# A change to a kernel

A Trainium2 kernel in raw Bass. Each change is traced through the code before it is run; then its result is given, and at the end why.

## The inputs

From the reference program:

~~~python
kernel_name = 'mk_early_fusion_d2_tok_img512_r4_6f2d3e'
~~~

The reference program's inputs, by name, type and shape:

~~~text
x: float32 [32, 1, 128, 128]
txt: float32 [32, 77, 128]
L0_tok_W1_w: float32 [128, 256]
L0_tok_W1_b: float32 [128]
L0_tok_W1_sw: float32 [128, 256]
L0_tok_W1_sb: float32 [128]
L0_tok_W2_w: float32 [128, 256]
L0_tok_W2_b: float32 [128]
L0_tok_W2_sw: float32 [128, 256]
L0_tok_W2_sb: float32 [128]
L0_tok_W3_w: float32 [128, 128]
L0_tok_W3_b: float32 [128]
L0_tok_eps_in1: float32 [256]
L0_tok_eps_out1: float32 [128]
L0_tok_eps_in2: float32 [256]
L0_tok_eps_out2: float32 [128]
L0_attn_w_qkv: float32 [384, 128]
L0_attn_w_proj: float32 [128, 128]
L0_attn_b_proj: float32 [128]
L0_ffn_gfc1_w: float32 [128, 128]
L0_ffn_gfc1_b: float32 [128]
L0_ffn_gfc2_w: float32 [8, 128]
L0_ffn_gfc2_b: float32 [8]
L0_ffn_W1: float32 [512, 128]
L0_ffn_b1: float32 [512]
L0_ffn_W2: float32 [128, 512]
L0_ffn_b2: float32 [128]
L0_ffn_ln_g: float32 [128]
L0_ffn_ln_b: float32 [128]
L0_ffn_tv_W1: float32 [8, 512, 128]
L0_ffn_tv_b1: float32 [8, 512]
L0_ffn_tv_W2: float32 [8, 128, 512]
L0_ffn_tv_b2: float32 [8, 128]
L0_ffn_tv_ln_g: float32 [8, 128]
L0_ffn_tv_ln_b: float32 [8, 128]
L1_attn_Wq: float32 [128, 128]
L1_attn_bq: float32 [128]
L1_attn_Wk: float32 [128, 128]
L1_attn_bk: float32 [128]
L1_attn_Wv: float32 [128, 128]
L1_attn_bv: float32 [128]
L1_attn_Wp: float32 [128, 128]
L1_attn_bp: float32 [128]
L1_ffn_gate_w: float32 [8, 128]
L1_ffn_biases: float32 [8]
L1_ffn_w1: float32 [8, 128, 256]
L1_ffn_w3: float32 [8, 128, 256]
L1_ffn_w2: float32 [8, 256, 128]
L1_ffn_sw1: float32 [128, 256]
L1_ffn_sw3: float32 [128, 256]
L1_ffn_sw2: float32 [256, 128]
~~~

## The kernel

This version passes the check below. Parts that the changes do not touch are left out, as marked.

~~~python
from contextlib import ExitStack
import concourse.bass as bass
from concourse import mybir
P = 128
B, NP_, NT, D = 32, 64, 77, 128
N = NP_ + NT
T = B * N
NTAIL = N - P
CH = 376
NCH = T // CH
SUB = 94
NSUB = CH // SUB
H, HD = 8, 16
KC = 40
HT = H * NTAIL
E = 8
F = 512
HID = 256
FW = F + 5
GB = 2 * N
LN_EPS = 1e-5
LN_MERGE = 0.03
BIG = 3.0e38
ALU = mybir.AluOpType
ACT = mybir.ActivationFunctionType
AX = mybir.AxisListType.X
F32 = mybir.dt.float32
F32R = mybir.dt.float32r
CONST = {}
# ... lines 30 to 35 left out
NCONST = _at
VECS = ["W1_b", "W1_sb", "W2_b", "W2_sb", "eps_out1", "eps_out2", "W3_b", "b_proj", "gfc1_b", "b2",
        "ln_g", "ln_b", "bq", "bk", "bv", "bp", "b1n", "b2n", "eo1", "eo2", "lng", "lnb", "bpn",
        "eps", "tmp0", "tmp1"]
VEC = {n: i for i, n in enumerate(VECS)}
SLOT = {n: i for i, n in enumerate(["W3", "gfc1", "proj", "v0", "Wq", "Wk", "Wv", "Wp",
                                    "n1a", "n1b", "n2a", "n2b", "gfc2", "gate", "tvg", "tvs"])}
UN = 2 * (E + 1)
ORDER = [E] + list(range(E))
PHASES = ["ln1", "attn0", "ln2", "ffn", "lnf", "lna", "attn1", "lnm", "moe"]
NORMS = ["ln1", "ln2", "lnf", "lna", "lnm"]
def is_known(u):
    return isinstance(u, int)
def reuse(eng, sem, u, depth):
    if is_known(u):
        if u >= depth:
            eng.wait_ge(sem, u - depth + 1)
    else:
        eng.wait_ge(sem, u - depth + 1)
def reuse3(eng, sem, u):
    if not is_known(u) or u >= 2:
        eng.wait_ge(sem, u * 3 - 3)
def run_steps(eng, units, lag, body, head):
    total = units + lag
    rounds = (units - head) // 2
    for t in range(head):
        body(t, t % 2)
    with eng.Fori(0, rounds) as i:
        for r in range(2):
            body(i * 2 + (head + r), r)
    for t in range(head + 2 * rounds, total):
        body(t, t % 2)
def live(t, k, units):
    return not is_known(t) or 0 <= t - k < units
def early_fusion(nc, x, txt, tok, attn0, ffn, attn1, moe, const, out, stop=99):
    with ExitStack() as ctx:
        def sb(name, shape, dt=F32, scope=None):
            return (scope or ctx).enter_context(nc.sbuf_tensor(name, shape, dt))
        sems = {}
        def S(name):
            if name not in sems:
                sems[name] = ctx.enter_context(nc.semaphore(name))
            return sems[name]
        ps = [ctx.enter_context(nc.psum_tensor(f"ps{i}", [P, 512], F32)) for i in range(2)]
        ps3a = ctx.enter_context(nc.psum_tensor("ps3a", [P, 3, 512], F32))
        ps3b = ctx.enter_context(nc.psum_tensor("ps3b", [P, 3, 512], F32))
        bank = [ps[0][:, :], ps[1][:, :]] + [ps3a[:, i, :] for i in range(3)] + [ps3b[:, i, :] for i in range(3)]
        hT = sb("hT", [P, T])
        xn = sb("xn", [P, T])
# ... lines 85 to 91 left out
        def C(name, rows=P):
            a, n = CONST[name]
            return cst[0:rows, a:a + n]
        def V(name, rows=P):
            return vec[0:rows, VEC[name]:VEC[name] + 1]
        def W(name):
            return wT[:, SLOT[name], :]
        used = [0]
        def take(n):
            a = used[0]
            used[0] += n
            assert used[0] <= arena.shape[1], used[0]
            return arena[:, a:a + n]
# ... lines 105 to 107 left out
        xT = take(2 * 2048).rearrange("p (k n) -> p k n", k=2)
# ... lines 109 to 138 left out
        wparts = sb("wparts", [P, 2, 3 * (E + 1) * HID], F32R)
        ln_late = sb("ln_late", [P, 4, CH])
        middle = ctx.enter_context(ExitStack())
        wraw_e = sb("wraw_e", [P, 3 * (E + 1) * HID], scope=middle)
# ... lines 143 to 186 left out
        m_o = sb("m_o", [P, NSUB, D])
        def expert(part, kind, e, k):
            at = (kind * (E + 1) + e) * HID + k * P
            return wparts[:, part, at:at + P]
        def chunk(buf, c, n=CH):
            return buf[:, bass.ds(c * n, n)]
        def sample(buf, b):
            return buf[:, bass.ds(b * N, N)]
        def meet(eng, phase):
            eng.drain().then_inc(S("phases_met"), 1)
            eng.wait_ge(S("phases_met"), 5 * (PHASES.index(phase) + 1))
        def merged_dst(w, c, s):
            if w == 0:
                return w1m[:, :, 0:F].rearrange("p b (j g) -> p g j b", j=8)[:, bass.ds(c * 8 + 2 * s, 2)]
            v = w2m[:, :, :].rearrange("p b (k j g) -> p g k j b", k=4, j=8)
            return v[:, bass.ds(c * 2 + s // 2, 1), 2 * (s % 2):2 * (s % 2) + 2].rearrange("p a k j b -> p (a k) j b")
        def gate_hidden(t):
            return hbuf[:, t % 4 // 2, 2 * (t % 2):2 * (t % 2) + 2, :]
        def merged_bias(b, k):
            return w1m[:, bass.ds(b, 1), F + k]
# ... lines 207 to 219 left out
        X0, X1, TEXT = range(0, 6), range(6, 12), range(12, 20)
        block = ctx.enter_context(nc.Block())
        @block.sync
        def _(sp):
# ... lines 224 to 245 left out
            for k in range(2):
                sp.dma_start(wqk[:, k, :], attn0["w_qkv"][128 * k:128 * k + 128]).then_inc(S("vec_in"), 16)
            for n, a in {"b_proj": attn0["b_proj"], "gfc1_b": ffn["gfc1_b"], "b2": ffn["b2"], "ln_g": ffn["ln_g"],
                         "ln_b": ffn["ln_b"], "bq": attn1["bq"], "bk": attn1["bk"], "bv": attn1["bv"], "bp": attn1["bp"]}.items():
                sp.dma_start(V(n), a.unsqueeze(1)).then_inc(S("vec_in"), 16)
            sp.dma_start(cst[0:KC, first:], const[0:KC, first:]).then_inc(S("select_in"), 16)
            sp.dma_start(tvb[0:E, 0:F], ffn["tv_b1"]).then_inc(S("tvb_in"), 16)
            sp.dma_start(tvb[0:E, F:F + D], ffn["tv_b2"]).then_inc(S("tvb_in"), 16)
            sp.dma_start(tvb[E:E + 1, 0:F], ffn["b1"].unsqueeze(0)).then_inc(S("tvb_in"), 16)
            sp.dma_start(tvb[E:E + 1, F:F + D], ffn["b2"].unsqueeze(0)).then_inc(S("tvb_in"), 16)
            sp.wait_ge(S("g9_ones"), 1)
            sp.dma_start(g9[0:E, B:B + 1], ffn["gfc2_b"].unsqueeze(1)).then_inc(S("g9_in"), 16)
            for ph in ("ln1", "attn0", "ln2", "ffn"):
                meet(sp, ph)
            for w, (tv, base) in enumerate((("tv_W1", "W1"), ("tv_W2", "W2")) if stop > 4 else ()):
                tvr = ffn[tv].rearrange("e (j g) c -> (e j) (g c)", j=8)
                bsr = ffn[base].rearrange("(j g) c -> j (g c)", j=8)
                def load(n, r):
                    if not (is_known(n) and n == 0):
                        sp.wait_ge(S("mg_mm"), n * 8 + (4 * r - 4))
                    at = (n * 2 + (r - 8 * w)) * 1024
                    sp.dma_start(tvc[0:64, r, :], tvr[:, bass.ds(at, 1024)]).then_inc(S(f"tv_in{r}"), 16)
                    sp.dma_start(tvc[64:72, r, :], bsr[:, bass.ds(at, 1024)]).then_inc(S(f"tv_in{r}"), 16)
                if w == 0:
                    load(0, 0)
                    load(0, 1)
                with sp.Fori(1 if w == 0 else 4, 4 if w == 0 else 8) as n:
                    for r in range(2):
                        load(n, r)
            meet(sp, "lnf")
            for i, (dst, src) in enumerate(((m_w1, "w1"), (m_w3, "w3"))):
                sp.dma_start(dst[:, 0:E, :], moe[src].rearrange("e d h -> d e h")).then_inc(S(f"moe_in{i}"), 16)
                sp.dma_start(dst[:, E, :], moe["s" + src]).then_inc(S(f"moe_in{i}"), 16)
            for k in range(2):
                sp.dma_start(m_w2[:, 0:E, k, :], moe["w2"].rearrange("e (k h) d -> k h e d", k=2)[k]).then_inc(S("moe_in2"), 16)
                sp.dma_start(m_w2[:, E, k, :], moe["sw2"].rearrange("(k h) d -> k h d", k=2)[k]).then_inc(S("moe_in2"), 16)
            meet(sp, "lna")
            for ph in ("attn1", "lnm"):
                meet(sp, ph)
            sp.dma_start(m_bias[0:SUB, :], moe["biases"].unsqueeze(0).to_broadcast([SUB, E])).then_inc(S("bias_in"), 16)
            meet(sp, "moe")
            o = out.rearrange("b n d -> (b n) d").rearrange("(c s p) d -> c p s d", s=NSUB, p=SUB)
            if stop > 8:
                sp.sem_inc(S("stored"), 16)
                with sp.Fori(0, NCH) as c:
                    sp.wait_ge(S("out_copied"), c + 1)
                    sp.dma_start(o[bass.ds(c, 1)].rearrange("a p s d -> (a p) s d"), m_o[0:SUB]).then_inc(S("stored"), 16)
                sp.wait_ge(S("stored"), 16 * (NCH + 1))
            else:
                for n, v in (("tvb_in", 64), ("g9_in", 16), ("moe_in0", 32), ("moe_in1", 32), ("moe_in2", 64), ("bias_in", 16), ("select_in", 16)):
                    sp.wait_ge(S(n), v)
                sp.dma_start(out.rearrange("b n d -> (b n d)").rearrange("(p t) -> p t", p=P), hT[:, :]).then_inc(S("stored"), 16)
                sp.wait_ge(S("stored"), 16)
        def route_pe(pe, t, done):
            if 0 <= t - 1 < NCH:
                pe.wait_ge(S("r_sc"), t)
                if t >= 2:
                    pe.wait_ge(S("r_s"), t - 1)
                for s in range(NSUB):
                    mm = pe.transpose(bank[7][0:SUB, s * E:(s + 1) * E], m_sc[0:E, (t - 1) % 2, s * SUB:(s + 1) * SUB], ident[0:E, 0:E])
                mm.then_inc(S("r_tr"), 1)
            if 0 <= t < NCH:
                pe.wait_ge(S("ln_out"), done + t + 1)
                pe.matmul(bank[6][0:E, 0:CH], W("gate")[:, 0:E], chunk(xn, t), start=True, stop=True).then_inc(S("r_mm"), 1)
        def route_act(act, t):
            if 0 <= t < NCH:
                act.wait_ge(S("r_mm"), t + 1)
                if t >= 2:
                    act.wait_ge(S("r_tr"), t - 1)
                act.copy(m_sc[0:E, t % 2, :], bank[6][0:E, 0:CH]).then_inc(S("r_sc"), 1)
        def route_dve(dve, t):
            if 0 <= t < NCH:
                dve.wait_ge(S("r_tr"), t + 1)
                dve.tensor_copy(m_s[0:SUB, t * NSUB:(t + 1) * NSUB, :], bank[7][0:SUB, 0:NSUB * E].rearrange("p (s e) -> p s e", e=E)).then_inc(S("r_s"), 1)
        def ln_pe(pe, name):
            done = NCH * NORMS.index(name)
            ln_a = ln_early if name in ("ln1", "ln2") else ln_late
            src = xn if name == "lnf" else hT
            def body(t, r):
                if live(t, 0, NCH):
                    if t >= 4:
                        pe.wait_ge(S("ln_out"), t + (done - 3))
                    pe.matmul(bank[r][:, 0:CH], C("centre"), chunk(src, t), start=True, stop=True).then_inc(S("ln_cen"), 1)
                if live(t, 2, NCH):
                    q = (r - 2) % 4
                    pe.wait_ge(S("ln_sq"), t + (done - 1))
                    if t >= 4:
                        pe.wait_ge(S("ln_var_read"), t + (done - 3))
                    pe.matmul(bank[4 + q % 2][:, 0:CH], C("average"), ln_a[:, q, :], start=True, stop=True).then_inc(S("ln_var"), 1)
            for t in range(NCH + 2):
                body(t, t % 4)
                if name == "lnm":
                    route_pe(pe, t - 4, done)
            if name == "lnm":
                for t in range(NCH - 2, NCH + 1):
                    route_pe(pe, t, done)
        def ln_act(act, name):
            done = NCH * NORMS.index(name)
            ln_a = ln_early if name in ("ln1", "ln2") else ln_late
            def body(t, r):
                if live(t, 0, NCH):
                    act.wait_ge(S("ln_cen"), t + (done + 1))
                    if t >= 4:
                        act.wait_ge(S("ln_out"), t + (done - 3))
                    act.activation(ln_a[:, r, :], bank[r][:, 0:CH], ACT.Square).then_inc(S("ln_sq"), 1)
                if live(t, 2, NCH):
                    q = (r - 2) % 4
                    act.wait_ge(S("ln_var"), t + (done - 1))
                    act.activation(ln_a[:, q, :], bank[4 + q % 2][:, 0:CH], ACT.Ln, bias=V("eps")).then_inc(S("ln_var_read"), 1)
                    act.wait_ge(S("ln_var_read"), t + (done - 1))
                    act.activation(ln_a[:, q, :], ln_a[:, q, :], ACT.Exp, scale=-0.5).then_inc(S("ln_rs"), 1)
            for t in range(NCH + 2):
                body(t, t % 4)
                if name == "lnm":
                    route_act(act, t - 4)
            if name == "lnm":
                for t in range(NCH - 2, NCH):
                    route_act(act, t)
        def ln_dve(dve, name):
            done = NCH * NORMS.index(name)
            ln_a = ln_early if name in ("ln1", "ln2") else ln_late
            def body(t, r):
                dve.wait_ge(S("ln_rs"), t + (done + 1))
                dve.tensor_tensor(chunk(xn, t), bank[r][:, 0:CH], ln_a[:, r, :], ALU.mult).then_inc(S("ln_out"), 1)
                if name == "lnf":
                    dve.wait_ge(S("ln_out"), t + (done + 1))
                    dve.tensor_scalar(chunk(xn, t), chunk(xn, t), V("lng"), V("lnb"), ALU.mult, ALU.add).then_inc(S("lnf_aff"), 1)
                    dve.wait_ge(S("lnf_aff"), t + 1)
                    dve.tensor_tensor(chunk(hT, t), chunk(hT, t), chunk(xn, t), ALU.add)
                if name == "lnm":
                    dve.wait_ge(S("ln_out"), t + (done + 1))
                    dve.tensor_copy(chunk(xh, t), chunk(xn, t)).then_inc(S("xh_ready"), 1)
            for t in range(NCH):
                body(t, t % 4)
                if name == "lnm":
                    route_dve(dve, t - 3)
            if name == "lnm":
                for t in range(NCH - 3, NCH):
                    route_dve(dve, t)
        @block.gpsimd
        def _(pool):
            pool.memset(V("eps"), LN_EPS).then_inc(S("eps_set"), 1)
            pool.memset(g9[:, B:B + 1], 1.0).then_inc(S("g9_ones"), 1)
            for c in range(4):
                pool.wait_ge(S("tok_n"), c + 1)
                pool.tensor_tensor(mish[:, c % 2, 4, :], mish[:, c % 2, 0, :], mish[:, c % 2, 2, :], ALU.mult).then_inc(S("tok_p"), 1)
            meet(pool, "ln1")
            pool.memset(tvc[64:P, :, :], 0.0).then_inc(S("tvc_zero"), 1)
            pool.memset(gblk[64:P, :, :], 0.0).then_inc(S("tvc_zero"), 1)
            meet(pool, "attn0")
            def stage0(t, r):
                reuse(pool, S("a_v_done"), t, 2)
                pool.tensor_copy(a_x[:, r, :], sample(xn, t)).then_inc(S("a_x_ready"), 1)
            if stop > 2:
                run_steps(pool, B, 0, stage0, 2)
            for ph in ("ln2", "ffn"):
                meet(pool, ph)
            if stop > 4:
                pool.wait_ge(S("mg_act"), 32)
                pool.wait_ge(S("mg_dve"), 32)
                def stage_w(t, r):
                    reuse(pool, S("f_y"), t, 2)
                    pool.tensor_copy(wst[:, r, F:2 * F], w2m[:, bass.ds(t, 1), :].rearrange("p a f -> p (a f)")).then_inc(S("f_w2"), 1)
                run_steps(pool, B, 0, stage_w, 2)
            meet(pool, "lnf")
            if stop > 6:
                pool.memset(b_v[:, :, :, :], 0.0).then_inc(S("b_v_zero"), 1)
            step = (E + 1) * HID
            for k in range(3):
                kind = slice(k * step, (k + 1) * step)
                pool.wait_ge(S(f"moe_in{k}"), 16 * (2 if k < 2 else 4))
                pool.tensor_copy(wparts[:, 0, kind], wraw_e[:, kind]).then_inc(S("w_high"), 1)
                pool.wait_ge(S("w_high"), k + 1)
                pool.tensor_tensor(wparts[:, 1, kind], wraw_e[:, kind], wparts[:, 0, kind].bitcast(F32), ALU.subtract)
            meet(pool, "lna")
            meet(pool, "attn1")
            def masked_keys(t, r):
                if live(t, 0, B):
                    pool.wait_ge(S("b_k_ready"), t + 1)
                    reuse3(pool, S("b_s_done"), t)
                    pool.tensor_tensor(b_km[:, r], b_k[:, r, :].unsqueeze(1).to_broadcast([P, H, N]),
                                       C("hmask").unsqueeze(2).to_broadcast([P, H, N]), ALU.mult).then_inc(S("b_km_ready"), 1)
                if live(t, 1, B):
                    q = (r - 1) % 2
                    reuse(pool, S("b_v_done"), t - 1, 2)
                    pool.tensor_copy(b_x[:, q, :], sample(xn, t - 1))
                    pool.tensor_copy(b_xt[:, q, :].rearrange("p (h n) -> p h n", h=H),
                                     xn[:, bass.ds((t - 1) * N + P, NTAIL)].unsqueeze(1).to_broadcast([P, H, NTAIL])).then_inc(S("b_x_ready"), 1)
            if stop > 6:
                run_steps(pool, B, 1, masked_keys, 4)
# ... lines 436 to 444 left out
                def low_parts(c):
                    for v in range(UN):
                        s = v % 3
                        pool.wait_ge(S("m_hi"), c * UN + (v + 1))
                        pool.tensor_tensor(m_hl[:, s, :], m_hf[:, s, :], m_hh[:, s, :].bitcast(F32), ALU.subtract).then_inc(S("m_lo"), 1)
# ... lines 450 to 453 left out
        def _(pe):
            pe.wait_ge(S("const_in"), 16)
            pe.wait_ge(S("psum_zero"), 8)
            def turn(units):
                sources = {"x0": ("xq_ready", 1), "x1": ("xq_ready", 2), "noisy": ("noisy", 2), "n0": ("nat_in", 16 * 12),
                           "n1": ("nat_in", 16 * 12), "text": ("txt_in", 16)}
                for u in units:
                    kind, srcs, _, rows = turns[u]
                    name, count = sources[kind]
                    pe.wait_ge(S(name), count)
                    if u >= 3:
                        pe.wait_ge(S("turned_out"), u - 2)
                    for i, (src, rows) in enumerate(srcs):
                        mm = pe.transpose(bank[5 + u % 3][:, i * rows:(i + 1) * rows], src, ident[0:rows, 0:rows])
                    mm.then_inc(S("turned"), 1)
            def gate_value(c):
                cols = slice(512 * c, 512 * c + 512)
                if c >= 2:
                    pe.wait_ge(S("tok_x"), c - 1)
                for j, n in enumerate(("n1", "n2")):
                    for k in range(2):
                        mm = pe.matmul(bank[2 * (c % 2) + j], W(n + "ab"[k]), xT[:, k, cols], start=k == 0, stop=k == 1)
                mm.then_inc(S("tok_g"), 1)
            def project(c):
                pe.wait_ge(S("tok_x"), c + 1)
                if c:
                    pe.wait_ge(S("tok_h"), c)
                pe.matmul(bank[4], W("W3"), tokx[:, c % 2, :], start=True, stop=True).then_inc(S("tok_y"), 1)
            turn(X0)
            pe.wait_ge(S("turned_out"), len(X0))
            gate_value(0)
            gate_value(1)
            turn(X1)
            pe.wait_ge(S("turned_out"), len(X0) + len(X1))
            project(0)
            gate_value(2)
            turn(TEXT[0:4])
            project(1)
            gate_value(3)
            turn(TEXT[4:8])
            project(2)
            pe.wait_ge(S("turned_out"), len(turns))
            pe.wait_ge(S("vec_in"), 16 * 11)
            pe.matmul(bank[5][:, 0:P], wqk[:, 0, :], wqk[:, 1, :], start=True, stop=True)
            pe.matmul(bank[5][:, P:2 * P], wN[:, SLOT["v0"], :], W("proj"), start=True, stop=True)
            pe.wait_ge(S("wp_scaled"), 1)
            pe.matmul(bank[5][:, 2 * P:2 * P + 1], W("Wp"), V("bv"), start=True, stop=True).then_inc(S("wprod"), 1)
            project(3)
            meet(pe, "ln1")
            if stop > 1:
                ln_pe(pe, "ln1")
            meet(pe, "attn0")
            def attn0_step(t, r):
                q = (r - 1) % 2
                if live(t, 0, B):
                    reuse(pe, S("a_u_ready"), t, 1)
                    pe.matmul(bank[0][:, 0:N], pq[:, 0, :], sample(xn, t), start=True, stop=True).then_inc(S("a_u_done"), 1)
                if live(t, 3, B):
                    pe.wait_ge(S("a_a_ready"), t - 2)
# ... lines 513 to 518 left out
                if live(t, 1, B):
# ... lines 520 to 522 left out
                    pe.matmul(sc[:, 0:N], a_u[:, q, 0:P], sample(xn, t - 1), start=True, stop=True)
                    pe.matmul(sc[0:NTAIL, N:2 * N], a_u[:, q, P:N], sample(xn, t - 1), start=True, stop=True, skip_group_check=True).then_inc(S("a_s_done"), 1)
                if live(t, 3, B):
                    pe.wait_ge(S("a_x_ready"), t - 2)
# ... lines 527 to 543 left out
            if stop > 4:
                for t in range(B // 2):
                    reuse(pe, S("gh_done"), t, 4)
                    pe.matmul(bank[t % 4][:, 0:GB], W("gfc1"), chunk(xn, t, GB), start=True, stop=True).then_inc(S("gh_mm"), 1)
                pe.wait_ge(S("gh_sum"), B // 2)
                pe.matmul(bank[4][0:E, 0:B], W("gfc2")[:, 0:E], ghm[:, :], start=True, stop=True).then_inc(S("g_mm"), 1)
# ... lines 550 to 552 left out
                for k in range(5):
                    mm = pe.matmul(bank[6][:, k * B:(k + 1) * B], tvb[:, k * P:(k + 1) * P], g9[:, 0:B], start=True, stop=True, skip_group_check=True)
                mm.then_inc(S("bm_mm"), 1)
                pe.wait_ge(S("gblk_ready"), 1)
                def merge(n, r):
                    pe.wait_ge(S(f"tv_in{r}"), n * 32 + 32)
                    for s in range(4):
                        if not (is_known(n) and n == 0):
                            pe.wait_ge(S("mg_act" if s % 2 == 0 else "mg_dve"), n * 4 + (2 * r + s // 2 - 3))
                        for k in range(2):
                            mm = pe.matmul(bank[4 * r + s][:, k * 256:(k + 1) * 256], tvc[:, r, (2 * s + k) * P:(2 * s + k + 1) * P],
                                           gblk[:, :, :].rearrange("p j b -> p (j b)"), start=True, stop=True, skip_group_check=True)
                        mm.then_inc(S("mg_mm"), 1)
                pe.wait_ge(S("bm_copied"), 1)
                for r in range(2):
# ... lines 568 to 573 left out
                def ffn_step(t, r):
                    if live(t, 0, B):
# ... lines 576 to 578 left out
                        for k in range(4):
                            mm = pe.matmul(bank[2 * r + k // 2][:, (k % 2) * N:(k % 2) * N + N], wst[:, r, k * P:(k + 1) * P],
                                           sample(xn, t), start=True, stop=True, skip_group_check=True)
                        mm.then_inc(S("f_mm"), 1)
                    if live(t, 1, B):
                        q = (r - 1) % 2
# ... lines 585 to 587 left out
                        reuse(pe, S("f_res"), t - 1, 2)
                        for k in range(4):
                            mm = pe.matmul(bank[4 + q][:, 0:N], wst[:, q, F + k * P:F + (k + 1) * P], hbuf[:, q, k, :],
                                           start=k == 0, stop=k == 3)
                        mm.then_inc(S("f_y"), 1)
                run_steps(pe, B, 1, ffn_step, 4)
            meet(pe, "lnf")
            if stop > 5:
                ln_pe(pe, "lnf")
            meet(pe, "lna")
            if stop > 6:
                ln_pe(pe, "lna")
            meet(pe, "attn1")
            def attn1_step(t, r):
                q = (r - 1) % 2
                if live(t, 0, B):
                    reuse(pe, S("b_vm_ready"), t - 2, 1)
                    if is_known(t) and 0 < t < 3:
                        pe.wait_ge(S("b_k_ready"), t)
                    xs = sample(xn, t)
                    pe.matmul(bank[0][:, 0:N], W("Wq"), xs, start=True, stop=True)
                    pe.matmul(bank[0][:, N:2 * N], W("Wk"), xs, start=True, stop=True, skip_group_check=True).then_inc(S("b_qk_done"), 1)
# ... lines 610 to 623 left out
                if live(t, 1, B):
                    pe.wait_ge(S("b_km_ready"), t)
                    pe.wait_ge(S("b_qm_ready"), t)
                    for g in range(3):
# ... lines 628 to 631 left out
                        if g == 2:
                            mm = pe.matmul(ps3a[0:HT, 2, 2 * N:3 * N], b_qm[:, q].rearrange("p h n -> p (h n)"), b_k[:, q, :], start=True, stop=True, skip_group_check=True)
                        mm.then_inc(S("b_s_done"), 1)
                if live(t, 2, B):
                    pe.wait_ge(S("b_x_ready"), t - 1)
                    pe.wait_ge(S("b_k_ready"), min(t + 1, B) if is_known(t) else t + 1)
                    pe.matmul(bank[0][:, 0:P], b_x[:, r, 0:P], W("Wv"), start=True, stop=True)
                    pe.matmul(bank[0][0:HT, P:2 * P], b_xt[:, r, :], W("Wv"),
# ... lines 640 to 654 left out
            if stop > 8:
                pe.wait_ge(S("comb"), 1)
                for c in range(NCH):
                    if c >= 8:
                        pe.wait_ge(S(f"ct{c % 2}"), c // 2 - 3)
                    for s in range(NSUB):
                        mm = pe.transpose(bank[c % 8][0:KC, s * SUB:(s + 1) * SUB], m_c40[0:SUB, c * NSUB + s, :], ident[0:SUB, 0:SUB])
                    mm.then_inc(S("ct_tr"), 1)
            meet(pe, "moe")
            if stop > 8:
                pe.sem_inc(S("m_tr"), 1)
                pe.sem_inc(S("m_y"), 3)
                def turn_out(cb):
                    pe.wait_ge(S("cb_taken"), cb + 1)
                    for s in range(NSUB):
                        mm = pe.transpose(bank[7][0:SUB, s * P:(s + 1) * P], m_f[:, s * SUB:(s + 1) * SUB], ident)
                    mm.then_inc(S("m_tr"), 1)
                def three(dst, e, kind, k, high, low, start, stop_):
                    pe.matmul(dst, expert(0, kind, e, k), high, start=start, stop=False)
                    pe.matmul(dst, expert(0, kind, e, k), low, start=False, stop=False)
                    return pe.matmul(dst, expert(1, kind, e, k), high, start=False, stop=stop_)
                def down(c, v):
                    if v == 0:
                        pe.wait_ge(S("m_f"), c + 1)
                    pe.wait_ge(S("m_lo"), c * UN + (v + 4))
                    three(bank[6][:, 0:CH], ORDER[v // 2], 2, v % 2, m_hh[:, v % 3, :], m_hl[:, v % 3, :], v == 0, v == UN - 1).then_inc(S("m_y"), 1)
                def chunk_pe(c, first=False):
                    for v in range(UN):
# ... lines 683 to 685 left out
                        three(bank[2 * s][:, 0:CH], ORDER[v // 2], 0, v % 2, chunk(xh, c), chunk(xl, c), True, True)
                        three(bank[2 * s + 1][:, 0:CH], ORDER[v // 2], 1, v % 2, chunk(xh, c), chunk(xl, c), True, True).then_inc(S("m_ab"), 1)
                        if v == 6 and not first:
                            pe.wait_ge(S("m_f"), c + 1)
# ... lines 690 to 711 left out
        def _(act):
# ... lines 713 to 723 left out
            act.activation(V("eo2"), V("tmp1"), ACT.Sqrt).then_inc(S("f_sqrt"), 1)
            act.preload_act_table_set("natural_log_exp_and_others")
            def turned(units):
                for u in units:
                    kind, srcs, dst, rows = turns[u]
                    act.wait_ge(S("turned"), u + 1)
                    act.copy(dst, bank[5 + u % 3][:, 0:len(srcs) * rows].rearrange("p (a b) -> p a b", a=len(srcs))).then_inc(S("turned_out"), 1)
            def gate_bias(c):
                act.wait_ge(S("tok_g"), c + 1)
                act.activation(mish[:, c % 2, 0, :], bank[2 * (c % 2)], ACT.Identity, bias=V("b1n")).then_inc(S("tok_gb"), 1)
            def gate_exp(c):
                act.wait_ge(S("tok_m"), c + 1)
                act.activation(mish[:, c % 2, 1, :], mish[:, c % 2, 1, :], ACT.Exp).then_inc(S("tok_e"), 1)
            turned(X0)
            act.wait_ge(S("n_b"), 2)
            gate_bias(0)
            gate_exp(0)
            gate_bias(1)
            turned(X1)
            gate_exp(1)
            gate_bias(2)
            turned(TEXT[0:4])
            gate_exp(2)
            gate_bias(3)
            turned(TEXT[4:8])
            gate_exp(3)
            act.wait_ge(S("wprod"), 1)
            act.copy(pq[:, :, :], bank[5][:, 0:2 * P].rearrange("p (a b) -> p a b", a=2))
            act.activation(V("bpn"), bank[5][:, 2 * P:2 * P + 1], ACT.Identity, bias=V("bp"))
            meet(act, "ln1")
            if stop > 1:
                ln_act(act, "ln1")
            meet(act, "attn0")
            def attn0_step(t, r):
                if live(t, 0, B):
# ... lines 759 to 778 left out
            if stop > 4:
# ... lines 780 to 793 left out
                def ffn_step(t, r):
                    if live(t, 0, B):
                        reuse(act, S("f_mm"), t, 2)
                        act.copy(wst[:, r, 0:F], w1m[:, bass.ds(t, 1), 0:F].rearrange("p a f -> p (a f)")).then_inc(S("f_w1"), 1)
                    if live(t, 1, B):
                        q = (r - 1) % 2
                        act.wait_ge(S("f_mm"), t)
                        reuse(act, S("f_y"), t - 1, 2)
                        act.activation(hbuf[:, q, 0, :], bank[2 * q][:, 0:N], ACT.Relu, bias=merged_bias(t - 1, 0))
                        act.activation(hbuf[:, q, 1, :], bank[2 * q][:, N:2 * N], ACT.Relu, bias=merged_bias(t - 1, 1)).then_inc(S("f_h_act"), 1)
                run_steps(act, B, 1, ffn_step, 4)
            meet(act, "lnf")
            if stop > 5:
                ln_act(act, "lnf")
            meet(act, "lna")
            if stop > 6:
                ln_act(act, "lna")
            meet(act, "attn1")
            def attn1_step(t, r):
                if live(t, 0, B):
                    act.wait_ge(S("b_qk_done"), t + 1)
                    reuse3(act, S("b_s_done"), t)
                    act.activation(b_q[:, r, :], bank[0][:, 0:N], ACT.Identity, bias=V("bq")).then_inc(S("b_q_ready"), 1)
                    reuse(act, S("b_km_ready"), t, 2)
# ... lines 818 to 846 left out
            if stop > 8:
                act.sem_inc(S("cb_taken"), 1)
                def out_act(n):
                    act.wait_ge(S("m_tr"), n + 1)
                    act.wait_ge(S("stored"), n * 16)
                    act.copy(m_o[0:SUB], bank[7][0:SUB].rearrange("p (s d) -> p s d", s=NSUB)).then_inc(S("out_copied"), 1)
                def high_part(c, v):
                    act.wait_ge(S("m_prod"), c * UN + (v + 4))
                    act.wait_ge(S("m_y"), c * UN + (v + 1))
                    act.copy(m_hh[:, v % 3, :], m_hf[:, v % 3, :]).then_inc(S("m_hi"), 1)
# ... lines 857 to 880 left out
        def _(dve):
            for i in range(8):
                dve.memset(bank[i], 0.0).then_inc(S("psum_zero"), 1)
            def gather_pixels(t):
                dve.wait_ge(S(f"x_in{t}"), 16)
                dve.tensor_copy(xq[:, t].rearrange("p w (r c) -> p w r c", c=16), xp[:, t].rearrange("p r w c -> p w r c")).then_inc(S("xq_ready"), 1)
# ... lines 887 to 893 left out
            for k in range(2):
                dve.scalar_tensor_tensor(ea[:, k, :], ei[:, k, :], V(f"eo{k + 1}"), sw[:, k, :], ALU.mult, ALU.mult).then_inc(S("n_sw"), 1)
                dve.tensor_scalar(V(f"b{k + 1}n"), V(f"W{k + 1}_sb"), V(f"eo{k + 1}"), V(f"W{k + 1}_b"), ALU.mult, ALU.add).then_inc(S("n_b"), 1)
            dve.wait_ge(S("n_sw"), 2)
            for k in range(2):
                s0 = SLOT["n1a"] + 2 * k
                dve.tensor_tensor(wN[:, s0:s0 + 2, :], ea[:, k, :].rearrange("p (a c) -> p a c", a=2),
                                  wraw[:, k, :].rearrange("p (a c) -> p a c", a=2), ALU.add).then_inc(S("noisy"), 1)
            gather_pixels(1)
            def clamp(c):
                dve.wait_ge(S("tok_gb"), c + 1)
                dve.tensor_scalar(mish[:, c % 2, 1, :], mish[:, c % 2, 0, :], 30.0, None, ALU.min).then_inc(S("tok_m"), 1)
            def to_stream(c):
                dve.wait_ge(S("tok_y"), c + 1)
                dve.scalar_tensor_tensor(hT[:, 8 * c * N:(8 * c + 8) * N].rearrange("p (b n) -> p b n", n=N)[:, :, 0:NP_],
                                         bank[4].rearrange("p (b n) -> p b n", n=NP_), V("W3_b"),
                                         C("pos").unsqueeze(1).to_broadcast([P, 8, NP_]), ALU.add, ALU.add).then_inc(S("tok_h"), 1)
            dve.wait_ge(S("w3b_in"), 16)
            clamp(0)
            for c in range(4):
                m = mish[:, c % 2]
                dve.wait_ge(S("tok_e"), c + 1)
                dve.scalar_tensor_tensor(m[:, 2, :], m[:, 1, :], 2.0, m[:, 1, :], ALU.add, ALU.mult).then_inc(S("tok_n"), 1)
                dve.wait_ge(S("tok_n"), c + 1)
                dve.tensor_scalar(m[:, 3, :], m[:, 2, :], 2.0, None, ALU.add).then_inc(S("tok_d"), 1)
                dve.wait_ge(S("tok_d"), c + 1)
                dve.reciprocal(m[:, 3, :], m[:, 3, :]).then_inc(S("tok_r"), 1)
                if c < 3:
                    clamp(c + 1)
                if c >= 1:
                    to_stream(c - 1)
                dve.wait_ge(S("tok_p"), c + 1)
                dve.wait_ge(S("tok_r"), c + 1)
                dve.tensor_tensor(m[:, 4, :], m[:, 4, :], m[:, 3, :], ALU.mult).then_inc(S("tok_q"), 1)
                dve.wait_ge(S("tok_q"), c + 1)
                dve.scalar_tensor_tensor(tokx[:, c % 2, :], bank[2 * (c % 2) + 1], V("b2n"), m[:, 4, :], ALU.add, ALU.mult).then_inc(S("tok_x"), 1)
                if c == 1:
                    dve.wait_ge(S("turned_out"), len(X0) + len(X1))
                    dve.tensor_scalar(W("Wp"), W("Wp"), D ** -0.5, None, ALU.mult).then_inc(S("wp_scaled"), 1)
            dve.wait_ge(S("vec_in"), 16 * 11)
            for k, (v, n) in enumerate((("ln_g", "lng"), ("ln_b", "lnb"))):
                dve.tensor_scalar(tvln[:, k, :], W("tvg" if k == 0 else "tvs")[:, 0:E], V(v), None, ALU.subtract).then_inc(S("ln_d"), 1)
                dve.wait_ge(S("ln_d"), 3 * k + 1)
                dve.tensor_reduce(V(n), tvln[:, k, :], AX, ALU.add).then_inc(S("ln_d"), 1)
                dve.wait_ge(S("ln_d"), 3 * k + 2)
                dve.tensor_scalar(V(n), V(n), LN_MERGE, V(v), ALU.mult, ALU.add).then_inc(S("ln_d"), 1)
            to_stream(3)
            meet(dve, "ln1")
# ... lines 942 to 944 left out
            def attn0_step(t, r):
# ... lines 946 to 965 left out
                if live(t, 4, B):
                    dve.wait_ge(S("a_o_done"), t - 3)
                    dve.scalar_tensor_tensor(sample(hT, t - 4), bank[3 + r][:, 0:N], V("b_proj"), sample(hT, t - 4), ALU.add, ALU.add).then_inc(S("a_h"), 1)
            if stop > 2:
                run_steps(dve, B, 4, attn0_step, 6)
# ... lines 971 to 974 left out
            if stop > 4:
                for t in range(B // 2):
                    dve.wait_ge(S("gh_done"), t + 1)
                    dve.tensor_reduce(ghm[:, 2 * t:2 * t + 2], gate_hidden(t), AX, ALU.add).then_inc(S("gh_sum"), 1)
                dve.wait_ge(S("g9_in"), 16)
                dve.wait_ge(S("g_mm"), 1)
                dve.memset(g9[:, 0:B], 1.0).then_inc(S("g9_ready"), 1)
                dve.wait_ge(S("g9_ready"), 1)
                dve.tensor_scalar(g9[0:E, 0:B], bank[4][0:E, 0:B], 1.0 / N, g9[0:E, B:B + 1], ALU.mult, ALU.add).then_inc(S("g9_ready"), 1)
                dve.wait_ge(S("grep_mm"), 1)
                dve.tensor_copy(gcol[:, :], bank[5][0:72, 0:B]).then_inc(S("gcol_ready"), 1)
# ... lines 986 to 999 left out
                def ffn_step(t, r):
                    if live(t, 0, B):
                        dve.wait_ge(S("f_mm"), t + 1)
                        reuse(dve, S("f_y"), t, 2)
                        for k in (2, 3):
                            ins = dve.tensor_scalar(hbuf[:, r, k, :], bank[2 * r + 1][:, (k - 2) * N:(k - 1) * N], merged_bias(t, k), 0.0, ALU.add, ALU.max)
                        ins.then_inc(S("f_h_dve"), 1)
                    if live(t, 1, B):
                        q = (r - 1) % 2
                        dve.wait_ge(S("f_y"), t)
                        dve.scalar_tensor_tensor(sample(xn, t - 1), bank[4 + q][:, 0:N], merged_bias(t - 1, 4), sample(xn, t - 1), ALU.add, ALU.add).then_inc(S("f_res"), 1)
                run_steps(dve, B, 1, ffn_step, 4)
            meet(dve, "lnf")
            if stop > 5:
                ln_dve(dve, "lnf")
            meet(dve, "lna")
            if stop > 6:
                ln_dve(dve, "lna")
            meet(dve, "attn1")
            def attn1_step(t, r):
                q = (r - 1) % 2
                if live(t, 2, B):
                    dve.wait_ge(S("b_e_ready"), t * 3 - 3)
                    dve.reciprocal(b_r[:, r, 0:8], b_s[:, r, 0:8]).then_inc(S("b_r1"), 1)
                    dve.reciprocal(b_r[0:HT, r, 8:9], b_s[0:HT, r, 8:9]).then_inc(S("b_r2"), 1)
# ... lines 1025 to 1032 left out
                if live(t, 4, B):
                    dve.wait_ge(S("b_y_done"), t - 3)
                    dve.scalar_tensor_tensor(sample(hT, t - 4), bank[1][:, 256:256 + N], V("bpn"), sample(hT, t - 4), ALU.add, ALU.add).then_inc(S("b_h"), 1)
                if live(t, 1, B):
                    for g in range(3):
# ... lines 1038 to 1068 left out
            if stop > 8:
# ... lines 1070 to 1072 left out
                def chain(ins):
                    count[0] += 1
                    ins.then_inc(S("router"), 1)
                    dve.wait_ge(S("router"), count[0])
                SB = NCH * NSUB
                s_, b_, one1, one2, tmp = m_s[0:SUB], m_t[0][0:SUB], m_t[1][0:SUB], m_t[2][0:SUB], m_t[3][0:SUB]
                mx = m_1[4][0:SUB, :]
                def wide(v):
                    return v.unsqueeze(2).to_broadcast([SUB, SB, E])
                def narrow(v):
                    return v.unsqueeze(1).to_broadcast([SUB, SB, E])
                def first_best(onehot, val):
                    chain(dve.tensor_reduce(mx, val, AX, ALU.max))
                    chain(dve.tensor_tensor(onehot, val, wide(mx), ALU.is_equal))
                    chain(dve.tensor_tensor(onehot, onehot, narrow(C("rank", SUB)), ALU.mult))
                    chain(dve.tensor_reduce(m_1[3][0:SUB, :], onehot, AX, ALU.max))
                    chain(dve.tensor_tensor(onehot, narrow(C("rank", SUB)), wide(m_1[3][0:SUB, :]), ALU.is_equal))
                def without(dst, val, onehot):
                    chain(dve.scalar_tensor_tensor(dst, onehot, -BIG, val, ALU.mult, ALU.add))
# ... lines 1092 to 1120 left out
            if stop > 8:
# ... lines 1122 to 1124 left out
                def finish(n):
                    dve.wait_ge(S("m_y"), n * UN + 3)
                    dve.wait_ge(S("m_tr"), n)
                    dve.tensor_tensor(m_f[:, :], bank[6][:, 0:CH], hT[:, bass.ds((n - 1) * CH, CH)], ALU.add).then_inc(S("m_f"), 1)
                def chunk_dve(c, first=False):
                    for v in range(UN):
# ... lines 1131 to 1135 left out
                        if e < E:
# ... lines 1137 to 1139 left out
                            dve.tensor_tensor(m_g[:, s, :], src, m_cb[:, e % 2, :], ALU.mult).then_inc(S(used_up), 1)
                            dve.wait_ge(S(used_up), c * E + (e + 1 + (2 if v % 2 == 1 else 0)))
                            src = m_g[:, s, :]
                        dve.wait_ge(S("m_lo"), c * UN + (v + 1))
# ... lines 1144 to 1150 left out
def diagonal(values, r):
    v = values[:, r].rearrange("p h n -> p (h n)")
    return bass.AP(v.tensor, v.offset, [v.ap[0], [P + HD, H], [1, HD]])
_INS = ['x', 'txt', 'L0_tok_W1_w', 'L0_tok_W1_b', 'L0_tok_W1_sw', 'L0_tok_W1_sb', 'L0_tok_W2_w', 'L0_tok_W2_b', 'L0_tok_W2_sw', 'L0_tok_W2_sb', 'L0_tok_W3_w', 'L0_tok_W3_b', 'L0_tok_eps_in1', 'L0_tok_eps_out1', 'L0_tok_eps_in2', 'L0_tok_eps_out2', 'L0_attn_w_qkv', 'L0_attn_w_proj', 'L0_attn_b_proj', 'L0_ffn_gfc1_w', 'L0_ffn_gfc1_b', 'L0_ffn_gfc2_w', 'L0_ffn_gfc2_b', 'L0_ffn_W1', 'L0_ffn_b1', 'L0_ffn_W2', 'L0_ffn_b2', 'L0_ffn_ln_g', 'L0_ffn_ln_b', 'L0_ffn_tv_W1', 'L0_ffn_tv_b1', 'L0_ffn_tv_W2', 'L0_ffn_tv_b2', 'L0_ffn_tv_ln_g', 'L0_ffn_tv_ln_b', 'L1_attn_Wq', 'L1_attn_bq', 'L1_attn_Wk', 'L1_attn_bk', 'L1_attn_Wv', 'L1_attn_bv', 'L1_attn_Wp', 'L1_attn_bp', 'L1_ffn_gate_w', 'L1_ffn_biases', 'L1_ffn_w1', 'L1_ffn_w3', 'L1_ffn_w2', 'L1_ffn_sw1', 'L1_ffn_sw3', 'L1_ffn_sw2']
def shape_constants(np):
    c = np.zeros((P, NCONST), np.float32)
    def put(name, a):
        at, n = CONST[name]
        c[0:a.shape[0], at:at + n] = a
# ... lines 1160 to 1178 left out
def build(nc, args, const, out, stop=99):
    def group(prefix):
        return {n[len(prefix):]: a for n, a in args.items() if n.startswith(prefix)}
    early_fusion(nc, args["x"], args["txt"], group("L0_tok_"), group("L0_attn_"), group("L0_ffn_"),
                 group("L1_attn_"), group("L1_ffn_"), const, out, stop)
def kernel(**inputs):
# ... lines 1185 to 1190 left out
    for name in _INS:
        a = _np.ascontiguousarray(inputs[name])
        arrays[f"in_{name}_dram"] = a
        args[name] = nc.dram_tensor(f"in_{name}_dram", a.shape, _mybir.dt.from_np(a.dtype), kind="ExternalInput").ap()
    arrays["shape_constants"] = shape_constants(_np)
    const = nc.dram_tensor("shape_constants", (P, NCONST), F32, kind="ExternalInput").ap()
    out = nc.dram_tensor("out_0_dram", (B, N, D), F32, kind="ExternalOutput").ap()
# ... lines 1198 to 1201 left out
~~~

## The check

Each version is built for the chip and then run in the instruction-level simulator with its race detector on. The run must end, and the outputs must be finite and agree with the reference within bounds. A version can fail by a data race, a semaphore race, a deadlock, NaN or inf, wrong values, a read of memory that it has not written, or a refusal by the build. The simulator fills memory that was never written with NaN and refuses most reads of bytes that still belong to an earlier tile.

## Change 1, to the kernel above

~~~diff
--- before.py
+++ after.py
@@ -364,7 +364,15 @@
         def ln_dve(dve, name):
             done = NCH * NORMS.index(name)
             ln_a = ln_early if name in ("ln1", "ln2") else ln_late
+            def high_part(k):
+                kind = slice(k * (E + 1) * HID, (k + 1) * (E + 1) * HID)
+                dve.wait_ge(S(f"moe_in{k}"), 16 * (2 if k < 2 else 4))
+                dve.tensor_copy(wparts[:, 0, kind], wraw_e[:, kind]).then_inc(S("w_high"), 1)
             def body(t, r):
+                if name == "lnf" and t in (5, 8):
+                    high_part(t // 8)
+                if name == "lna" and t == 0:
+                    high_part(2)
                 dve.wait_ge(S("ln_rs"), t + (done + 1))
                 dve.tensor_tensor(chunk(xn, t), bank[r][:, 0:CH], ln_a[:, r, :], ALU.mult).then_inc(S("ln_out"), 1)
                 if name == "lnf":
@@ -413,8 +421,6 @@
             step = (E + 1) * HID
             for k in range(3):
                 kind = slice(k * step, (k + 1) * step)
-                pool.wait_ge(S(f"moe_in{k}"), 16 * (2 if k < 2 else 4))
-                pool.tensor_copy(wparts[:, 0, kind], wraw_e[:, kind]).then_inc(S("w_high"), 1)
                 pool.wait_ge(S("w_high"), k + 1)
                 pool.tensor_tensor(wparts[:, 1, kind], wraw_e[:, kind], wparts[:, 0, kind].bitcast(F32), ALU.subtract)
             meet(pool, "lna")
~~~

### Trace

1. Hunk 1 adds `high_part(k)` to `ln_dve`. It waits on `moe_in{k}`, copies `wraw_e[:, kind]` (F32) into `wparts[:, 0, kind]` (F32R), and increments `w_high`. It is called from `body` for `lnf` at t = 5 and 8, and for `lna` at t = 0. Hunk 2 removes the same `moe_in{k}` wait, copy and increment from the pool loop. The pool loop keeps `pool.wait_ge(S("w_high"), k + 1)` and the subtraction into `wparts[:, 1, kind]`. No PSUM bank or shape changes.

2. Call counts. T = 32·141 = 4512 and NCH = 4512/376 = 12, so t runs 0..11 and both 5 and 8 occur. `t // 8` gives 0 at t = 5 and 1 at t = 8. `stop` is 99, so `ln_dve(dve, "lnf")` and `ln_dve(dve, "lna")` both run. `ln1`, `ln2` and `lnm` meet neither condition. `w_high` therefore gets three increments, all from one engine, with k = 0, 1, 2 in order, and pool wants 1, 2, 3. The totals agree.

3. Are the source bytes present for k = 0 and 1? In `lnf`, after `meet(sp, "lnf")`, SP issues two DMAs on `moe_in0` and two on `moe_in1`, each adding 16. The DVE wait is 32, the full count of both DMAs, so no partial count can meet it. Those DMAs wait for nothing from DVE inside the phase, so DVE stalls at most until they land. For k = 2, four DMAs add 16 each on `moe_in2` and the wait is 64, which also matches.

4. Removed pool waits: can pool read `wraw_e` too early in the subtraction? It now waits only for `w_high` ≥ k+1. That increment sits on the DVE copy, which was issued after the DVE wait for `moe_in{k}` and has itself read those bytes. The DMA data is ordered before pool's read through that chain. The read of `wparts[:, 0, kind]` is ordered by the same increment. Pool writes part 1 and DVE writes part 0, so they do not overlap.

5. Operand legality and neighbours. The copy is SBUF to SBUF on VectorE, with a slice of 9·256 = 2304 columns, and three slices make 6912, the width of `wraw_e`. The neighbours at t = 5 are the `tensor_tensor` on `hT` and `xn` chunk 4 and the wait on `ln_rs`; none touches `wparts` or `wraw_e`. Port sharing with GpSimd only blocks one party for an instruction; it gives no wrong data.

6. Does the move of k = 2 into `lna` stay reachable? The DVE order is `meet(dve, "lnf")`, `ln_dve(dve, "lnf")`, `meet(dve, "lna")`, `ln_dve(dve, "lna")`. Its third copy is thus behind `meet(dve, "lna")`. The pool order is `meet(pool, "lnf")`, the `b_v` memset, the loop for k = 0, 1, 2, then `meet(pool, "lna")`. The wait for `w_high` ≥ 3 is in front of pool's meeting.

7. Real values at the meeting. `meet` does `eng.drain().then_inc(S("phases_met"), 1)` and then waits for 5·(index+1). For `lna` the index is 5, so the target is 30. After `lnf` began, the value is 25. SP, PE, ACT and DVE add one each, giving 29. DVE then holds at ≥ 30 with `w_high` = 2. Pool passes k = 0 on `w_high` = 1 and k = 1 on `w_high` = 2, then holds at k = 2 on `w_high` ≥ 3. Its drain, the thirtieth increment, is never issued.

8. Could something else supply either count? The printed increments of `w_high` are only those in `high_part`, and the pool one is removed. Another source for `phases_met` would have to be a sixth meeting participant. The block has five engines and each meets once per phase. The omitted part of the pool program begins after `masked_keys`, beyond the stuck wait, so it cannot help. The cycle closes: DVE waits for pool's arrival, and pool waits for DVE's third copy.

9. Does any other failure come before it? The first two copies in `lnf` are ordered (steps 3 to 5), and before `lnf` nothing changed. `w_high` has a single incrementing engine, so its waits are unambiguous.

10. Weighing. The only fault found is the cycle across the `lna` meeting. It does not depend on timing: every schedule reaches `phases_met` = 29 and `w_high` = 2. The forecast is a deadlock at the entry of `lna`.

Verdict before the run: it deadlocks (chance of passing: 2 in 100).

### Result

The version deadlocked.

~~~text
DeadlockException: Deadlock detected!
simulate(): machine quiescent with 34 timeline(s) still parked — deadlock:
  The program has branches, so an instruction said to be still to come may never run.
  Core 0: DVE is stuck at I-5463 (EventSemaphore, just before kernel.py:370): phases_met (Sem113) is 29 and must be >= 30. PL I-310 (Drain, just before kernel.py:432) would add 1, but comes 1 instruction after I-309, where PL is stuck; 15 more instructions would add to it.
  Core 0: PE is stuck at I-1359 (Matmult, kernel.py:328): phases_met (Sem113) is 29 and must be >= 30. PL I-310
~~~

## Trying a fix

Step 7 found this fault: DVE's wait for `phases_met` ≥ 30 stands at 29 because PL is stuck at I-309, one instruction before its Drain I-310. The message is cut inside PE's line. The third copy must precede `meet(dve, "lna")`, so it belongs in `lnf`.

~~~diff
--- before.py
+++ after.py
@@ -370,8 +370,6 @@
                 dve.tensor_copy(wparts[:, 0, kind], wraw_e[:, kind]).then_inc(S("w_high"), 1)
             def body(t, r):
-                if name == "lnf" and t in (5, 8):
-                    high_part(t // 8)
-                if name == "lna" and t == 0:
-                    high_part(2)
+                if name == "lnf" and t in (5, 8, 11):
+                    high_part(t // 3 - 1)
                 dve.wait_ge(S("ln_rs"), t + (done + 1))
                 dve.tensor_tensor(chunk(xn, t), bank[r][:, 0:CH], ln_a[:, r, :], ALU.mult).then_inc(S("ln_out"), 1)
~~~

With t = 5, 8 and 11, `t // 3 - 1` gives 0, 1 and 2, and `NCH` = 12 reaches all three. DVE now makes all three `w_high` increments before `meet(dve, "lna")`, so PL can pass its loop and arrive. The four `moe_in2` loads are issued by SP before its own `lna` meeting and reach 64. The remaining risk is an overlap or ordering hidden in left-out lines; the copies stay in the phase where PL made them, so it is small. Chance of passing: 94 in 100.

The patched version passed the check.

The run confirms that all three copies in `lnf` end the deadlock and pass the check; the patched version was not run on a chip. The patch cures the fault and gives up only the third copy's place in `lna`. The try's "must precede `meet(dve, "lna")`" holds only while pool's third wait stays before its own meeting; moving that trip behind `meet(pool, "lna")` is another place to mend, tested by no run.

## Why change 1 failed

The deciding rule comes from the code: a wait before a barrier must not need an increment that another participant issues after it. Before the change pool issued each copy itself, in front of its wait for that copy and in front of `meet(pool, "lna")`, so no wait on `w_high` crossed a meeting. A chip would hang as well, since the Trainium skill's page on debugging hangs names an unsatisfiable set of semaphore waits as a cause.

The trace in hindsight. The forecast before the first run was right. Steps 6 and 7 decided it, and both hold. The run confirmed the stalled meeting that they derived. The value 2 of `w_high` follows from the code and is not in the printed part of the message. Step 8 sets aside left-out pool lines because they come after the stuck wait, which is sound. The pass of the patched version agrees with steps 2 to 5: the totals, the load waits and the order of the copies were in order, and the place of the third copy was the fault.

To carry over. When a producer moves to another engine in a kernel with all-engine meetings, check that no wait in front of a meeting needs an increment that the new engine issues behind that meeting; an increment in front of the meeting may be waited for on either side. Equal totals of increments and waits do not show that the last increment can be reached.
